# A change to a kernel

A Trainium2 kernel in raw Bass. Each change is traced through the code before it is run; then its result is given, and at the end why.

## The inputs

From the reference program:

~~~python
kernel_name = 'mk_early_fusion_d1_tok_img768_r4_2a2ab4'
~~~

The reference program's inputs, by name, type and shape:

~~~text
x: float32 [32, 3, 96, 96]
txt: float32 [32, 128, 192]
L0_tok_ln1_g: float32 [768]
L0_tok_ln1_b: float32 [768]
L0_tok_W_lin: float32 [768, 192]
L0_tok_b_lin: float32 [192]
L0_tok_ln2_g: float32 [192]
L0_tok_ln2_b: float32 [192]
L0_tok_pos_embedding: float32 [1, 37, 192]
L0_tok_cls_token: float32 [1, 1, 192]
L0_attn_Wq: float32 [192, 192]
L0_attn_bq: float32 [192]
L0_attn_Wk: float32 [192, 192]
L0_attn_bk: float32 [192]
L0_attn_Wv: float32 [192, 192]
L0_attn_bv: float32 [192]
L0_ffn_ln1_g: float32 [192]
L0_ffn_ln1_b: float32 [192]
L0_ffn_in_w: float32 [576, 192]
L0_ffn_in_b: float32 [576]
L0_ffn_out_w: float32 [192, 192]
L0_ffn_out_b: float32 [192]
L0_ffn_mlp_w1: float32 [192, 768]
L0_ffn_mlp_b1: float32 [768]
L0_ffn_mlp_w2: float32 [768, 192]
L0_ffn_mlp_b2: float32 [192]
L0_ffn_ln2_g: float32 [192]
L0_ffn_ln2_b: float32 [192]
L0_ffn_gate_w: float32 [4, 192]
L0_ffn_gate_b: float32 [4]
L0_ffn_exp_w1: float32 [4, 192, 768]
L0_ffn_exp_b1: float32 [4, 768]
L0_ffn_exp_w2: float32 [4, 768, 192]
L0_ffn_exp_b2: float32 [4, 192]
~~~

## The kernel

This version passes the check below. Parts that the changes do not touch are left out, as marked.

~~~python
from contextlib import ExitStack
import numpy as np
import concourse.bass as bass
from concourse import mybir
F32 = mybir.dt.float32
F32R = mybir.dt.float32r
ALU = mybir.AluOpType
ACT = mybir.ActivationFunctionType
AX_X = mybir.AxisListType.X
P = 128
B = 32
NPATCH = 36
NIMG = NPATCH + 1
NTXT = 128
S = NIMG + NTXT
D = 192
DA = D + 1
PD = 768
HID = 768
NH = 12
HD = D // NH
# ... lines 22 to 24 left out
KP = PD // P
KH = HID // P
KD = (128, 64)
KA = (128, 65)
EPS = 1e-5
TB = 120
TG = 4
GT = TB * TG
GROUPS = B * S // GT
assert GROUPS * GT == B * S
# ... lines 35 to 43 stand in the diff
class Steps:
    def __init__(self, sem, eng):
        self.sem, self.eng, self.base, self.k = sem, eng, 0, 0
    def at(self, base):
        self.base, self.k = base, 0
    def link(self, ins):
        self.k += 1
        ins.then_inc(self.sem, 1)
        self.eng.wait_ge(self.sem, self.base + self.k)
    def link_aggregate(self, ins, pad):
        self.link(ins)
        self.eng.memset(pad, 0.0)
def build_program(nc, a, out):
    ctx = ExitStack()
    def sem(name):
        return ctx.enter_context(nc.semaphore(name))
    def sb(stack, name, shape, dt=F32):
        return stack.enter_context(nc.sbuf_tensor(name, shape, dt))
    h1d = nc.dram_tensor("h1_scratch", [B, S, D], F32, kind="Internal").ap()
    x1d = nc.dram_tensor("x1_scratch", [B, S, D], F32, kind="Internal").ap()
    PS = ctx.enter_context(nc.psum_tensor("PS", [P, 8, 512], F32))
# ... lines 65 to 73 left out
    one = ExitStack()
    consts = sb(one, "consts", [P, width(CONST_COLS)])
    AT = sb(one, "AT", [P, 2, DA])
    XP = sb(one, "XP", [P, PD])
    XN = sb(one, "XN", [P, PD])
    XNT = sb(one, "XNT", [P, KP, P])
# ... lines 80 to 82 left out
    XA = sb(one, "XA", [P, 3, DA])
    XM = sb(one, "XM", [P, 2, DA])
    image_of = sb(one, "image_of", [P, 2])
    XAT = sb(one, "XAT", [P, 2, 2, D])
    GS = sb(one, "GS", [P, 2, 2, DA])
    T1 = sb(one, "T1", [P, 2, 2, D])
    PM = sb(one, "PM", [P, 2, 2, D])
    U = sb(one, "U", [P, 3, D])
    Z = sb(one, "Z", [P, 3, D])
# ... lines 92 to 104 stand in the diff
    ow = sb(one, "ow", [P, 2, D])
    rec = sb(one, "rec", [P, 3, NH])
    CN = sb(one, "CN", [P, 3, D])
    CNT = sb(one, "CNT", [P, 2, 3 * P])
    st = sb(one, "st", [P, 5, 3, 6])
    mv = sb(one, "mv", [P, 5, 3, 2])
    ve = sb(one, "ve", [P, 5, 3])
# ... lines 112 to 115 left out
    lnp_rep = sb(setup, "lnp_rep", [P, KP, P])
    fb_rep = sb(setup, "fb_rep", [P, 2, P])
    vbT = sb(setup, "vbT", [P, 2, P])
    setup_consts = sb(setup, "setup_consts", [P, width(SETUP_COLS)])
    setup.close()
    runs = {}
    for tensor, cols in ((setup_consts, SETUP_COLS), (consts, CONST_COLS)):
        at = 0
        for name, shape in cols:
            n = int(np.prod(shape))
# ... lines 126 to 132 stand in the diff
    PT = sb(one, "PT", [P, 6, 3, 2 * D])
    H1 = sb(one, "H1", [P, 3, D])
    X1 = sb(one, "X1", [P, 3, D])
    rb2 = sb(one, "rb2", [1, NF, D])
    rw1 = sb(one, "rw1", [P, NF, 2, HID])
    rw2 = sb(one, "rw2", [P, NF, KH, D])
    one.close()
    two = ctx
# ... lines 141 to 184 left out
    pool_step = sem("pool_step")
# ... lines 186 to 196 left out
    lin_ps = sem("lin_ps")
    h1_ready = sem("h1_ready")
    h1_stored = sem("h1_stored")
    u_ready = sem("u_ready")
    ub_ready = sem("ub_ready")
    z_ready = sem("z_ready")
    zT_ps = sem("zT_ps")
# ... lines 204 to 210 stand in the diff
    max_ready = sem("max_ready")
    prob_ready = sem("prob_ready")
    probT_ps = sem("probT_ps")
    probT_dve_ready = sem("probT_dve_ready")
    probT_act_ready = sem("probT_act_ready")
    ctxT_ps = sem("ctxT_ps")
# ... lines 217 to 223 left out
    x1_ready = sem("x1_ready")
# ... lines 225 to 244 left out
    down_ps = sem("down_ps")
    down_read = sem("down_read")
    var2_ready = sem("var2_ready")
    rstd2_ready = sem("rstd2_ready")
    z2_ready = sem("z2_ready")
    acc_init = sem("acc_init")
# ... lines 251 to 257 stand in the diff
        src = PS[:, 4 + g % 2, 0:3 * P]
        dst = PT[:, 3 * r + c, :, :]
        if t < 2:
            return dst[:, :, D * t:D * t + P], src.rearrange("p (h q) -> p h q", h=3)
        return dst.rearrange("p h (b q) -> p h b q", b=2)[:, :, :, P:D], src.rearrange("p (h b q) -> p h b q", h=3, b=2)
    UPS = NF * KH
# ... lines 264 to 274 left out
    def bc(ap, n):
        return ap.rearrange("(o d) -> o d", o=1).to_broadcast([n, ap.shape[-1]])
    @block.sync
    def _(sp):
# ... lines 279 to 286 left out
        for k in range(2):
            sp.dma_start(ow[64 * k:P, k, :], a["out_wT"][P * k:P * k + KD[k], :]).then_inc(const_in, 16)
        load_pair(0)
        def store_tile(i, src, dst, done):
            sp.dma_start(dst[bass.ds(2 * i, 2), NIMG:S, :].rearrange("b p d -> p b d"), src[:, 0:2, :]).then_inc(done, 16)
            for b in range(2):
                sp.dma_start(dst[bass.ds(2 * i + b, 1), 0:NIMG, :].rearrange("o n d -> (o n) d"),
                             src[64 * b:64 * b + NIMG, 2, :]).then_inc(done, 16)
# ... lines 295 to 299 left out
        def x1_store(i):
            sp.wait_ge(x1_ready, i + 1)
            store_tile(i, X1, x1d, x1_stored)
        pair(0, True)
        nvec = [0]
        def vec(dst, src):
            sp.dma_start(dst, src).then_inc(vec_in, 16)
# ... lines 307 to 337 left out
        def rows(t, n):
            return t.rearrange("b s d -> (b s) d")[bass.ds(n * GT, GT), :].rearrange("(a p) d -> p a d", p=TB)
        def load_x(n):
            sp.dma_start(X[:, :, :], rows(x1d, n)).then_inc(x_in, 16)
        def load_hh(n):
            sp.dma_start(HH[:, :, :], rows(h1d, n)).then_inc(hh_in, 16)
        def group(n, x_load, hh_load):
# ... lines 345 to 351 left out
            sp.dma_start(rows(out, n), ACC[:, :, :]).then_inc(out_stored, 16)
# ... lines 353 to 363 left out
    def _(pool):
        nc.gpsimd.memset(XP[:, :], 0.0).then_inc(zeroed, 1)
        nc.gpsimd.memset(ow[0:64, 1, :], 0.0)
        nc.gpsimd.memset(ident[:, :], 0.0).then_inc(ident_ready, 1)
        pool.wait_ge(ident_ready, 1)
        nc.gpsimd.affine_select(out=ident[:, :], in_=ident[:, :], compare_op=ALU.not_equal, fill=1.0, base=0,
# ... lines 370 to 375 stand in the diff
        nc.gpsimd.memset(VX[:, 0, :, :, HD:HD + 1], 1.0)
        nc.gpsimd.memset(VX[:, 1, :, :, :], 0.0).then_inc(vx_zeroed, 1)
        pool.wait_ge(vx_zeroed, 1)
        for half in range(2):
            own = VX[64 * half:64 * half + NIMG, 1, :, :, HD:HD + 1].rearrange("p b (g s r) e -> p (b g) s r e", s=2, r=2)
# ... lines 381 to 387 stand in the diff
            nc.gpsimd.tensor_tensor(rs[:, k - 1, 0:n], ve[:, k - 1, 0:n], eps_half[:, 0:n], ALU.pow).then_inc(rstd_ready, 1)
        def pre(j, x1_before):
            for k, n in ((1, 1), (2, 1), (3, 3)):
                rstd(j * 5, k, n)
            pool.wait_ge(xa_ready, j + 1)
            nc.gpsimd.tensor_tensor(XM[:, :, :], XA[:, 2, :].unsqueeze(1).to_broadcast([P, 2, DA]),
                                    image_of[:, :].unsqueeze(2).to_broadcast([P, 2, DA]), ALU.mult).then_inc(xm_ready, 1)
# ... lines 395 to 397 left out
            if x1_before is not None:
                pool.wait_ge(x1_ready, x1_before)
            for t in range(3):
                last = nc.gpsimd.tensor_tensor(UB[:, t, :], U[:, t, :], ob[:, :], ALU.add)
            last.then_inc(ub_ready, 1)
        pre(0, None)
        with pool.Fori(0, PAIRS - 1) as i:
            pre(i + 1, i + 1)
# ... lines 406 to 415 stand in the diff
        def gates_and_acc(n):
            pool.wait_ge(ldiff_ready, n + 1)
            nc.gpsimd.tensor_tensor(lex[:, :, :], euler[:, :, :], ldf[:, :, :], ALU.pow).then_inc(lexp_ready, 1)
            pool.wait_ge(hh_in, n * 16 + 16)
            pool.wait_ge(out_stored, n * 16 + 1)
            nc.gpsimd.tensor_tensor(ACC[:, :, :], X2[:, :, :], HH[:, :, :], ALU.add).then_inc(acc_init, 1)
# ... lines 422 to 427 left out
    def _(act):
        def copy(dst, src, scale=1.0):
            return nc.scalar.activation(dst, src, ACT.Copy, scale=scale)
        act.wait_ge(setup_ps, 1)
        copy(AT[:, 0, :], PS[:, 0, 0:DA], float(D) ** -0.5)
        copy(AT[0:65, 1, :], PS[0:65, 0, DA:2 * DA], float(D) ** -0.5).then_inc(setup_act, 1)
# ... lines 434 to 436 left out
        def transposed(dst, bank, rows, ready):
            copy(dst[:, 0, :, :], PS[:, bank, 0:2 * D].rearrange("p (b c) -> p b c", b=2))
            copy(dst[0:rows, 1, :, :], PS[0:rows, bank + 1, 0:2 * D].rearrange("p (b c) -> p b c", b=2)).then_inc(ready, 1)
        def exps(i, u):
# ... lines 441 to 443 left out
            for c in range(3):
                for r in range(2):
                    to = r * (NTXT + 64)
                    last = nc.scalar.activation(PX[:, u % 2, c, to:to + S], PS[:, 2 * (u % 2) + r, c * S:(c + 1) * S], ACT.Exp,
                                                bias=nb[:, u, 3 * r + c:3 * r + c + 1], scale=HEAD_SCALE)
# ... lines 449 to 460 left out
        def lin_mat(j, step):
            dst, w = ((GS, DA), (T1, D), (PM, D))[step]
            for b in range(2):
                act.wait_ge(lin_mat_ps, j * 6 + 2 * step + b + 1)
                copy(dst[:, b, 0, 0:w], PS[:, 6 + b, 0:w])
                copy(dst[0:65, b, 1, 0:w], PS[0:65, 6 + b, w:2 * w]).then_inc(lin_mat_ready, 1)
        def zT(j):
# ... lines 468 to 484 stand in the diff
            copy(CT[:, 0:2, P * b:P * b + P], src[:, :, 0:P])
            copy(CT[:, 0:2, 2 * P + 64 * b:2 * P + 64 * b + 64], src[:, :, P:D]).then_inc(ctxT_ready, 1)
        def w1_high(f):
            if f == 0:
                act.wait_ge(v_ready, PAIRS)
                act.wait_ge(ub_ready, PAIRS)
# ... lines 491 to 496 left out
        def body(i, j):
# ... lines 498 to 513 left out
            pre or w1_high(2)
            pre and lin_mat(j, 1)
            pre and lin_mat(j, 2)
            core and exps(i, 5)
            core and probsT(i, 13)
            core and contextsT(i, 0)
            core and probsT(i, 15, 17)
# ... lines 521 to 528 stand in the diff
        body(PAIRS - 1, None)
        act.wait_ge(x1_ready, PAIRS)
        nc.scalar.activation(ones[:, :], ident[:, 0:TB], ACT.Copy, scale=0.0, bias=1.0).then_inc(phase_done, 1)
        act.wait_ge(phase_done, 3)
        w2_high(0)
        w1_high(NF - 1)
        for f in range(1, NF):
            w2_high(f)
        def split_high(n, which):
            act.wait_ge(actT_ps, n * 2 + which + 1)
            if which == 0:
                copy(XH[:, which, :], PS[:, 0, 0:GT])
                copy(XS[0:64, which, :], PS[0:64, 1, 0:GT]).then_inc(actT_hi, 1)
                return
            for k, high in ((0, XH[:, which, :]), (1, XS[0:64, which, :])):
                for to in (ZF[0:KD[k], k, :], high):
                    last = nc.scalar.activation(to, PS[0:KD[k], k, 0:GT], ACT.Identity,
                                                bias=b2c[0:KD[k], k:k + 1], scale=g2c[0:KD[k], k:k + 1])
            last.then_inc(actT_hi, 1)
        def gelus(base, slot, at, ms=range(KH)):
            for m in ms:
                act.wait_ge(up_ps, base + m + 1)
                act.wait_ge(hid_ready, base + m + 1)
                nc.scalar.activation(GF[:, m % 3, :], PS[:, 2 + m % 2, 0:GT], ACT.Gelu,
                                     bias=b1c[:, slot, m:m + 1], scale=1.0).then_inc(gelu_ready, 1)
                if high_by_act(slot, m):
                    act.wait_ge(gelu_ready, base + m + 1 + 2)
                    copy(GH[:, at, m, :], GF[:, m % 3, :]).then_inc(high_ready, 1)
        def group(n, more):
# ... lines 558 to 561 left out
            for turn, slot in list(enumerate(order(more)))[1:]:
# ... lines 563 to 567 left out
        gelus(0, 0, 0)
        split_high(0, 1)
        with act.Fori(0, GROUPS - 1) as n:
            group(n, True)
        group(GROUPS - 1, False)
    @block.vector
    def _(dve):
# ... lines 575 to 584 stand in the diff
        cp(fb_rep[0:64, 1, :], fb[0:64, 1:2].to_broadcast([64, P])).then_inc(setup_dve, 1)
# ... lines 586 to 605 stand in the diff
        setup_steps = steps.k
        def stats(j, k, src, n, wide=False):
            for t in range(2 if wide else n):
                last = nc.vector.bn_stats(st[:, k - 1, t, :], src(t))
            steps.link_aggregate(last, pad[:, 0:1])
            for t in range(n):
                last = nc.vector.bn_aggr(mv[:, k - 1, t, :], st[:, k - 1, 0:2, :] if wide else st[:, k - 1, t, :])
            steps.link(last)
            ts(ve[:, k - 1, 0:n], mv[:, k - 1, 0:n, 1], EPS, None, ALU.add).then_inc(var_ready, 1)
        def normed(j, k, src, dst, n):
            dve.wait_ge(rstd_ready, j * 5 + k)
            for t in range(n):
                last = ts(dst(t), src(t), mv[:, k - 1, t, 0:1], rs[:, k - 1, t:t + 1], ALU.subtract, ALU.mult)
# ... lines 619 to 624 left out
        def token_stats(j):
            dve.wait_ge(tok_ps, j + 1)
            steps.link(tt(Y[:, :], PS[:, 6, 0:D], lin_bias[:, :], ALU.add))
            stats(j, 2, lambda t: Y[:, :], 1)
        def tokens(j):
            dve.wait_ge(rstd_ready, j * 5 + 2)
            steps.link(stt(Y2[:, :], Y[:, :], mv[:, 1, 0, 0:1], g2m[:, :], ALU.subtract, ALU.mult))
            steps.link(stt(H[:, 2, :], Y2[:, :], rs[:, 1, 0:1], b2m[:, :], ALU.mult, ALU.add))
# ... lines 633 to 636 left out
        def lin_out(j):
            dve.wait_ge(lin_ps, j + 1)
            dve.wait_ge(h1_stored, j * 48 + 1)
            tt(H1[:, 0:2, :], PS[:, 6, 0:2 * D].rearrange("p (t d) -> p t d", t=2), H[:, 0:2, :], ALU.add)
            tt(H1[:, 2, :], PS[:, 7, 0:D], H[:, 2, :], ALU.add).then_inc(h1_ready, 1)
# ... lines 642 to 649 left out
        def z_low(j):
            dve.wait_ge(zT_high, j + 1)
            tt(ZL[:, :], PS[:, 6, 0:2 * D], ZH[:, :].bitcast(F32), ALU.subtract)
            tt(ZS[64:P, :], PS[0:64, 7, 0:2 * D], ZS[0:64, :].bitcast(F32), ALU.subtract).then_inc(zT_ready, 1)
        def z_out(j):
            normed(j, 5, lambda t: U[:, t, :], lambda t: Z[:, t, :], 3).then_inc(z_ready, 1)
        def values(j):
            dve.wait_ge(v_ps, j + 1)
            cp(VX[:, 0, :, :, 0:HD], PS[:, 6, 0:2 * D].rearrange("p (b h e) -> p b h e", b=2, h=NH))
            for half in range(2):
                dst = VX[64 * half:64 * half + NIMG, 1, :, :, 0:HD].rearrange("p b (g s r) e -> p (b g) s r e", s=2, r=2)[:, :, half]
                src = PS[0:NIMG, 7, 0:2 * D].rearrange("p (g s f) -> p g s f", g=6, s=2)[:, :, half, :]
                last = cp(dst, src.rearrange("p g (r e) -> p g r e", r=2))
            last.then_inc(v_ready, 1)
        def maxima(i, u):
            dve.wait_ge(score_ps, i * 6 + u + 1)
            src = PS[:, 2 * (u % 2):2 * (u % 2) + 2, 0:3 * S].rearrange("p a (s k) -> p a s k", s=3)
            steps.link(nc.vector.tensor_reduce(mx[:, u, :].rearrange("p (a s) -> p a s", a=2), src, AX_X, ALU.max))
            ts(nb[:, u, :], mx[:, u, :], -HEAD_SCALE, None, ALU.mult).then_inc(max_ready, 1)
        def probsT(i, *gs):
# ... lines 670 to 675 stand in the diff
            cp(CT[:, 2, 0:2 * P].rearrange("p (b q) -> p b q", b=2), src[:, :, 0:P])
            cp(CT[:, 2, 2 * P:3 * P].rearrange("p (b q) -> p b q", b=2), src[:, :, P:D]).then_inc(ctxT2_ready, 1)
        def contexts(i):
            for t in range(3):
                dve.wait_ge(ctx_ps, i * 3 + t + 1)
                src = PS[:, 3 + t, 0:NH * 32].rearrange("p (h e) -> p h e", h=NH)
                steps.link(nc.vector.reciprocal(rec[:, t, :], src[:, :, HD]))
                tt(CN[:, t, :].rearrange("p (h e) -> p h e", h=NH), src[:, :, 0:HD],
                   rec[:, t, :].unsqueeze(2).to_broadcast([P, NH, HD]), ALU.mult).then_inc(ctx_ready, 1)
        def normedT(i):
            dve.wait_ge(cnT_ps, i + 1)
            cp(CNT[:, 0, :], PS[:, 0, 0:3 * P])
            cp(CNT[:, 1, :], PS[:, 1, 0:3 * P]).then_inc(cnT_ready, 1)
        def x1_out(i):
# ... lines 690 to 697 stand in the diff
                last = tt(w1r[:, f, 2 * k + 1, :], rw1[:, f, k, :], w1r[:, f, 2 * k, :].bitcast(F32), ALU.subtract)
            last.then_inc(w1lo_ready, 1)
        def w2_low(f):
            dve.wait_ge(w2hi_ready, f + 1)
            tt(w2r[:, f, :, D:2 * D], rw2[:, f, :, :], w2r[:, f, :, 0:D].bitcast(F32), ALU.subtract).then_inc(w2lo_ready, 1)
        def body(i, j):
            core, pre = i is not None, j is not None
# ... lines 705 to 725 left out
            core and maxima(i, 5)
            pre and u_stats(j, j if core else None)
            core and probsT(i, 14)
            pre and z_out(j)
            core and probsT(i, 16)
            core and contextsT(i)
# ... lines 732 to 738 stand in the diff
        before = steps.base + steps.k
        N_STEPS = 22
        with dve.Fori(0, PAIRS - 1) as i:
            steps.at(before + i * N_STEPS)
            body(i, i + 1)
            assert steps.k == N_STEPS, steps.k
        steps.at(before + (PAIRS - 1) * N_STEPS)
        body(PAIRS - 1, None)
        steps.at(steps.base + steps.k)
        steps.link(nc.vector.memset(b2r[:, :, :].bitcast(F32), 0.0))
# ... lines 749 to 751 left out
        steps.link(cp(b2r[0:1, :, :], rb2[:, :, :]))
        tt(b2r[32:33, :, :], rb2[:, :, :], b2r[0:1, :, :].bitcast(F32), ALU.subtract)
        for k in range(2):
            steps.link(cp(gwr[:, 2 * k, :], gwf[:, k, :]))
            tt(gwr[:, 2 * k + 1, :], gwf[:, k, :], gwr[:, 2 * k, :].bitcast(F32), ALU.subtract)
# ... lines 757 to 764 left out
        def split_low(n, which):
            dve.wait_ge(actT_hi, n * 2 + which + 1)
            full = (ZF[:, 0, :], ZF[0:64, 1, :]) if which else (PS[:, 0, 0:GT], PS[0:64, 1, 0:GT])
            tt(XL[:, which, :], full[0], XH[:, which, :].bitcast(F32), ALU.subtract)
            tt(XS[64:P, which, :], full[1], XS[0:64, which, :].bitcast(F32), ALU.subtract).then_inc(actT_ready, 1)
# ... lines 770 to 772 left out
        def hidden(base, slot, at, ms=range(KH)):
            for m in ms:
# ... lines 775 to 777 left out
                else:
                    dve.wait_ge(gelu_ready, base + m + 1 + 2)
                    steps.link(cp(GH[:, at, m, :], GF[:, m % 3, :]))
                tt(GL[:, at, m, :], GF[:, m % 3, :], GH[:, at, m, :].bitcast(F32),
                   ALU.subtract).then_inc(hid_ready, 1)
        def accumulate(base, slot):
            for t in range(TG):
                dve.wait_ge(down_ps, base + t + 1)
                w = comb[:, t, slot - 1:slot]
                steps.link(stt(ACC[:, t, :], PS[0:TB, 4 + t, 0:D], w, ACC[:, t, :], ALU.mult, ALU.add))
                last = stt(ACC[:, t, :], PS[0:TB, 4 + t, D:2 * D], w, ACC[:, t, :], ALU.mult, ALU.add)
                last.then_inc(down_read, 1)
                if slot == NF - 1 and t == TG - 1:
                    dve.wait_ge(down_read, base + TG + 4)
                    cp(den[:, 0:1], den[:, 1:2]).then_inc(out_ready, 1)
        def mlp_out(base):
            for t in range(TG):
                dve.wait_ge(down_ps, base + t + 1)
            steps.link(tt(X2[:, :, :], PS[0:TB, 4:8, 0:D], X[:, :, :], ALU.add))
            steps.link(tt(X2[:, :, :], PS[0:TB, 4:8, D:2 * D], X2[:, :, :], ALU.add))
# ... lines 798 to 800 left out
            steps.link_aggregate(last, pad[:, 0:1])
            for t in range(TG):
                last = nc.vector.bn_aggr(mv2[:, t, :], st2[:, t, :])
            steps.link(last)
            ts(ve2[:, :], mv2[:, :, 1], EPS, None, ALU.add).then_inc(var2_ready, 1)
        def x2_normed(n):
            dve.wait_ge(rstd2_ready, n + 1)
            for t in range(TG):
                last = ts(Z2[:, t, :], X2[:, t, :], mv2[:, t, 0:1], rs2[:, t:t + 1], ALU.subtract, ALU.mult)
            last.then_inc(z2_ready, 1)
        def gate_logits(n):
            dve.wait_ge(gate_ps, n + 1)
            steps.link(tt(lg[:, :, :], PS[0:TB, 0, GT:GT + TG * NE].rearrange("p (t e) -> p t e", t=TG),
                          gbb[0:TB, :].unsqueeze(1).to_broadcast([TB, TG, NE]), ALU.add))
            nc.vector.tensor_reduce(top[:, :], lg[:, :, :], AX_X, ALU.max)
            for t in range(TG):
                lj = lg[:, t, :].unsqueeze(1).to_broadcast([TB, NE, NE])
                le = lg[:, t, :].unsqueeze(2).to_broadcast([TB, NE, NE])
                tt(gtm[:, t, :, :], lj, le, ALU.is_gt)
                last = tt(eqm[:, t, :, :], lj, le, ALU.is_equal)
            steps.link(last)
            tt(ldf[:, :, :], lg[:, :, :], top[:, :].unsqueeze(2).to_broadcast([TB, TG, NE]), ALU.subtract).then_inc(ldiff_ready, 1)
        def gate_weights(n):
            steps.link(tt(eqm[:, :, :, :], eqm[:, :, :, :],
                          tri[0:TB, :, :].unsqueeze(1).to_broadcast([TB, TG, NE, NE]), ALU.mult))
            steps.link(tt(gtm[:, :, :, :], gtm[:, :, :, :], eqm[:, :, :, :], ALU.add))
            steps.link(nc.vector.tensor_reduce(rank[:, :, :], gtm[:, :, :, :], AX_X, ALU.add))
            dve.wait_ge(lexp_ready, n + 1)
            steps.link(stt(gex[:, :, :], rank[:, :, :], 2.0, lex[:, :, :], ALU.is_lt, ALU.mult))
            steps.link(nc.vector.tensor_reduce(den[:, :], gex[:, :, :], AX_X, ALU.add))
            steps.link(nc.vector.reciprocal(den[:, :], den[:, :]))
            steps.link(tt(comb[:, :, :], gex[:, :, :], den[:, :].unsqueeze(2).to_broadcast([TB, TG, NE]), ALU.mult))
# ... lines 833 to 864 left out
        first = steps.base + steps.k
# ... lines 866 to 868 left out
        with dve.Fori(0, GROUPS - 1) as n:
            steps.at(first + n * N2)
            highs_before[0], highs[0] = first_highs + n * n_highs, 0
            group(n, True)
            assert steps.k == N2, steps.k
        steps.at(first + (GROUPS - 1) * N2)
# ... lines 875 to 877 left out
    def _(pe):
        def mm(o, l, r, start=True, stop=True):
            return nc.tensor.matmul(o, l, r, start=start, stop=stop)
        def tr(o, x, rows=P):
            return nc.tensor.transpose(o, x, ident[0:rows, 0:rows])
        pe.wait_ge(const_in, NCONST * 16)
        pe.wait_ge(ident_ready, 2)
        for m in range(2):
            for k in range(2):
                last = mm(PS[0:KA[m], 0, m * DA:(m + 1) * DA], wka[0:KD[k], k, P * m:P * m + KA[m]], wqa[0:KD[k], k, :], k == 0, k == 1)
        last.then_inc(setup_ps, 1)
        pe.wait_ge(setup_dve, 1)
# ... lines 890 to 898 stand in the diff
        pe.wait_ge(setup_dve, 2)
        tr(PS[:, 5, 0:P], vb[:, 0:P])
        tr(PS[:, 5, P:2 * P], vb[:, 64:D]).then_inc(setup_ps, 1)
        pe.wait_ge(setup_act, 2)
        for k in range(2):
            last = mm(PS[:, 6, 0:D], vbT[:, k, :], ow[:, k, :], k == 0, k == 1)
        last.then_inc(setup_ps, 1)
        pe.wait_ge(attn_const_ready, 1)
        def transpose_set(x, bank, rows, ps):
            for k in range(2):
                w = rows[k]
                o = PS[0:w, bank + k, 0:2 * D].rearrange("p (b c) -> p b c", b=2)
                for b in range(2):
                    tr(o[:, b, 0:P], x[:, b, P * k:P * k + w])
                last = tr(o[:, :, P:D], x[:, 2, P * k:P * k + w])
            last.then_inc(ps, 1)
# ... lines 915 to 928 stand in the diff
                        else:
                            for b in range(2):
                                last = mm(PS[64 * b:64 * b + 64, bank, col + at:col + at + n], q[:, D * b + P:D * b + D],
                                          k[:, D * b + key:D * b + key + n])
            last.then_inc(score_ps, 1)
        def transpose_probs(i, u, cs=range(3)):
# ... lines 935 to 946 left out
        def patches_T(j, core):
# ... lines 948 to 950 left out
            for k in range(KP):
                last = tr(PS[:, 6 + k // 4, P * (k % 4):P * (k % 4) + P], XN[:, P * k:P * k + P])
            last.then_inc(xnT_ps, 1)
        def patch_tokens(j):
            pe.wait_ge(xnT_ready, j + 1)
            for k in range(KP):
                last = mm(PS[:, 6, 0:D], XNT[:, k, :], wlin[:, k, :], k == 0, k == KP - 1)
# ... lines 958 to 961 left out
        def lin_gram(j):
            pe.wait_ge(xaT_ready, j + 1)
            pe.wait_ge(xm_ready, j + 1)
            for b in range(2):
                for m in range(2):
                    o = PS[0:KA[m], 6 + b, m * DA:(m + 1) * DA]
                    mm(o, XA[:, b, P * m:P * m + KA[m]], XA[:, b, :], True, False)
                    last = mm(o, XM[:, b, P * m:P * m + KA[m]], XM[:, b, :], False, True)
                last.then_inc(lin_mat_ps, 1)
        def lin_product(j, step):
            for b in range(2):
                pe.wait_ge(lin_mat_ready, j * 6 + 2 * step + b + 1)
                for m in range(2):
                    for k in range(2):
                        l = (GS[0:KA[k], b, k, P * m:P * m + KA[m]], AT[0:KA[k], k, P * m:P * m + KA[m]])[step]
                        r = (wva[0:KA[k], k, :], T1[0:KA[k], b, k, :])[step]
                        last = mm(PS[0:KA[m], 6 + b, m * D:(m + 1) * D], l, r, k == 0, k == 1)
                last.then_inc(lin_mat_ps, 1)
        def lin_tokens(j):
            for b in range(2):
                pe.wait_ge(lin_mat_ready, j * 6 + 5 + b)
                for k in range(2):
                    mm(PS[:, 6, b * D:(b + 1) * D], XAT[0:KA[k], k, b, 0:P], PM[0:KA[k], b, k, :], k == 0, k == 1)
            for b in range(2):
                for k in range(2):
                    last = mm(PS[64 * b:64 * b + 64, 7, 0:D], XAT[0:KA[k], k, b, P:D], PM[0:KA[k], b, k, :], k == 0, k == 1)
            last.then_inc(lin_ps, 1)
        def z_T(j):
            pe.wait_ge(z_ready, j + 1)
            transpose_set(Z, 6, KD, zT_ps)
        def split_product(o, ws, cols, weights_stay, first_of=None):
            zh, zl, zs = (cols(t) for t in (ZH, ZL, ZS))
            parts = ((ws[:, 0], zh), (ws[:, 1], zh), (ws[:, 0], zl), (ws[:, 2], zs), (ws[:, 3], zs))
            for n, (w, z) in enumerate(parts):
                if n == 2 and first_of is not None:
                    pe.wait_ge(zT_ready, first_of + 1)
                last = mm(o, *((w, z) if weights_stay else (z, w)), n == 0, n == 4)
            return last
        def queries_keys(j, ms):
# ... lines 1001 to 1011 stand in the diff
                last = split_product(PS[0:64, 7, b * D:(b + 1) * D], wvr, lambda t: t[:, D * b + P:D * b + D], False)
            last.then_inc(v_ps, 1)
        def contexts_T(i, b):
            if b == 0:
                pe.wait_ge(v_ready, i + 1)
                pe.wait_ge(probT_act_ready, i * 9 + 6)
                pe.wait_ge(probT_dve_ready, i * 9 + 6)
            for c in range(3):
# ... lines 1020 to 1024 left out
                for k in range(2):
                    for j in range(4):
                        half, r = j // 2, j % 2
                        last = mm(PS[32 * j:32 * j + 32, bank, col:col + D], VX[:, k, b, 4 * c + j, :],
                                  PT[:, 3 * r + c, half if k == 0 else 2, D * b:D * b + D], k == 0, k == 1)
# ... lines 1030 to 1036 left out
                last.then_inc(ctx_ps, 1)
        def normed_T(i):
            for t in range(3):
                pe.wait_ge(ctx_ready, i * 3 + t + 1)
                for k in range(2):
                    last = tr(PS[:, k, P * t:P * t + P], CN[:, t, 64 * k:64 * k + P])
            last.then_inc(cnT_ps, 1)
# ... lines 1044 to 1050 stand in the diff
        def body(i, j):
            core, pre = i is not None, j is not None
            core and scores(i, 0)
            core and values(i)
            core and scores(i, 1)
            pre and patches_T(j, core)
            core and transpose_probs(i, 0, (0, 1))
# ... lines 1058 to 1070 left out
            pre and lin_product(j, 0)
            pre and lin_product(j, 1)
            pre and lin_tokens(j)
            core and scores(i, 5)
            core and transpose_probs(i, 4)
            core and contexts_T(i, 0)
            core and transpose_probs(i, 5)
# ... lines 1078 to 1086 stand in the diff
            body(i, i + 1)
        body(PAIRS - 1, None)
        def transpose_group(x, ps):
            for t in range(TG):
                for k in range(2):
                    last = tr(PS[0:KD[k], k, TB * t:TB * t + TB], x[:, t, P * k:P * k + KD[k]], TB)
            last.then_inc(ps, 1)
        def up(base, slot, ms=range(KH)):
            which = int(slot > 0)
            xh, xl, xs = XH[:, which, :], XL[:, which, :], XS[:, which, :]
            for m in ms:
                o = PS[:, 2 + m % 2, 0:GT]
                w = w1r[:, slot, :, P * m:P * m + P]
                pe.wait_ge(gelu_ready, base + m + 1)
                mm(o, w[:, 0, :], xh, True, False)
                mm(o, w[:, 0, :], xl, False, False)
                mm(o, w[:, 1, :], xh, False, False)
                mm(o, w[:, 2, :], xs, False, False)
                mm(o, w[:, 3, :], xs, False, True).then_inc(up_ps, 1)
        def down(base, up_base, slot, at):
            for t in range(TG):
# ... lines 1108 to 1110 left out
                pe.wait_ge(down_read, base + t + 1)
                for k in range(KH):
                    mm(bank[:, 0:2 * D], GH[:, at, k, TB * t:TB * t + TB], w2r[:, slot, k, :], k == 0, False)
                    mm(bank[:, 0:D], GL[:, at, k, TB * t:TB * t + TB], w2r[:, slot, k, 0:D], False, False)
                mm(bank[:, 0:D], ones[:, :], b2r[:, slot, :], False, True).then_inc(down_ps, 1)
        def gate(n):
            pe.wait_ge(actT_ready, n * 2 + 2)
            for t in range(TG):
                o = PS[0:TB, 0, GT + NE * t:GT + NE * t + NE]
                cols = slice(TB * t, TB * t + TB)
                mm(o, XH[:, 1, cols], gwr[:, 0, :], True, False)
                mm(o, XL[:, 1, cols], gwr[:, 0, :], False, False)
                mm(o, XH[:, 1, cols], gwr[:, 1, :], False, False)
                mm(o, XS[:, 1, cols], gwr[:, 2, :], False, False)
                last = mm(o, XS[:, 1, cols], gwr[:, 3, :], False, True)
# ... lines 1126 to 1161 left out
_RENAMED = {
    "txt": "txt", "lnp_g": "L0_tok_ln1_g", "lnp_b": "L0_tok_ln1_b", "W_lin": "L0_tok_W_lin", "b_lin": "L0_tok_b_lin",
    "ln2_g": "L0_tok_ln2_g", "ln2_b": "L0_tok_ln2_b", "pos": "L0_tok_pos_embedding", "cls": "L0_tok_cls_token",
    "Wq": "L0_attn_Wq", "bq": "L0_attn_bq", "Wk": "L0_attn_Wk", "bk": "L0_attn_bk", "bv": "L0_attn_bv",
    "f1_g": "L0_ffn_ln1_g", "f1_b": "L0_ffn_ln1_b", "in_b": "L0_ffn_in_b", "out_b": "L0_ffn_out_b",
    "mlp_w1": "L0_ffn_mlp_w1", "mlp_b1": "L0_ffn_mlp_b1", "mlp_w2": "L0_ffn_mlp_w2", "mlp_b2": "L0_ffn_mlp_b2",
    "f2_g": "L0_ffn_ln2_g", "f2_b": "L0_ffn_ln2_b", "gate_b": "L0_ffn_gate_b",
    "exp_w1": "L0_ffn_exp_w1", "exp_b1": "L0_ffn_exp_b1", "exp_w2": "L0_ffn_exp_w2", "exp_b2": "L0_ffn_exp_b2",
}
_TRANSPOSED = {"WvT": "L0_attn_Wv", "in_wT": "L0_ffn_in_w", "out_wT": "L0_ffn_out_w", "gate_wT": "L0_ffn_gate_w"}
def attention_constants(np_, v):
    f = np_.zeros
# ... lines 1174 to 1180 stand in the diff
        c["b2m"][64 * b:64 * b + NIMG] = v["pos"][0, 0:NIMG]
        c["clsb"][64 * b + 1:64 * b + NIMG] = v["ln2_b"]
        c["clsb"][64 * b] = v["cls"].reshape(-1)
    for k in range(2):
        rows, n = slice(128 * k, 128 * k + KD[k]), KD[k]
        for name, w, bias in (("wqa", "Wq", "bq"), ("wka", "Wk", "bk")):
            c[name][0:n, k, 0:D], c[name][0:n, k, D] = v[w][rows], v[bias][rows]
# ... lines 1188 to 1200 stand in the diff
    import numpy as _np
    import concourse.bacc as _bacc
    from concourse import mybir as _mybir
    from concourse.bass_utils import run_bass_kernel_spmd as _run
# ... lines 1205 to 1219 stand in the diff
        arrays[f"in_{name}"] = v
        args[name] = nc.dram_tensor(f"in_{name}", v.shape, _mybir.dt.from_np(v.dtype), kind="ExternalInput").ap()
    out = nc.dram_tensor("out", (32, 165, 192), _mybir.dt.from_np(_np.dtype("float32")), kind="ExternalOutput").ap()
    build_program(nc, args, out)
    r = _run(nc, [arrays], core_ids=[0])
    return r.results[0]["out"]
~~~

## The check

Each version is built for the chip and then run in the instruction-level simulator with its race detector on. The run must end, and the outputs must be finite and agree with the reference within bounds. A version can fail by a data race, a semaphore race, a deadlock, NaN or inf, wrong values, a read of memory that it has not written, or a refusal by the build. The simulator fills memory that was never written with NaN and refuses most reads of bytes that still belong to an earlier tile. The race detector takes semaphore waits and drains, with what follows from them, as order. Queue order serves between TensorE's matmuls and transposes, except in the row-tile case below; on another engine it does not order a compute instruction's write after an earlier compute instruction's read, whatever the distance. It also counts as data races, when nothing orders them, two engines on one PSUM bank and 32-partition quadrant, reads included; two matmuls from different row tiles of one tiling mode into one bank and quadrant; and two Pool instructions in which different Q7 cores both read or both write the same 16 partitions, the cores being counted from each operand's start partition. A wait on an engine's compute instruction covers its earlier compute instructions. Most reads of SBUF or PSUM bytes last written under another tensor's name are refused, padding included.

## Change 1, to the kernel above

~~~diff
--- before.py
+++ after.py
@@ -35,9 +35,13 @@
 PXW = NTXT + 64 + S
 TILE_OF = (0, 2, 1)
 HEAD_SCALE = float(HD) ** -0.5
-SETUP_COLS = (("wqa", (2, DA)), ("wka", (2, DA)), ("wqk", (2, 6, NH // 3, 32)), ("wv", (2, D)), ("fg", (2,)), ("fb", (2,)),
+QK_COLS = list(range(0, 128)) + list(range(D, D + 128)) + [w * D + 128 + 32 * half + e for half in range(2) for w in range(2)
+                                                           for e in range(32)]
+HEAD_IN = [4 * half + 2 * c + r if c < 2 else 8 + 2 * half + r for c in range(3) for half in range(2) for r in range(2)]
+V_COLS = [h * HD + e for h in HEAD_IN for e in range(HD)]
+SETUP_COLS = (("wqa", (2, DA)), ("wka", (2, DA)), ("wqk", (2, 3, P)), ("wv", (2, D)), ("fg", (2,)), ("fb", (2,)),
               ("lnp_g", (KP,)), ("lnp_b", (KP,)), ("clsb", (D,)))
-CONST_COLS = (("wlin", (KP, D)), ("lin_bias", (D,)), ("g2m", (D,)), ("b2m", (D,)), ("qkb", (6,)), ("vb", (D,)), ("wva", (2, D)),
+CONST_COLS = (("wlin", (KP, D)), ("lin_bias", (D,)), ("g2m", (D,)), ("b2m", (D,)), ("qkb", (3,)), ("vb", (D,)), ("wva", (2, D)),
               ("ob", (D,)))
 def width(cols):
     return sum(int(np.prod(shape)) for _, shape in cols)
@@ -92,13 +96,14 @@
     ZH = sb(one, "ZH", [P, 2 * D], F32R)
     ZL = sb(one, "ZL", [P, 2 * D], F32R)
     ZS = sb(one, "ZS", [P, 2 * D], F32R)
-    wqkr = sb(one, "wqkr", [P, 4, 6, P], F32R)
+    wqkr = sb(one, "wqkr", [P, 4, 3, P], F32R)
     wvr = sb(one, "wvr", [P, 4, D], F32R)
     UB = sb(one, "UB", [P, 3, D])
-    parity = sb(one, "parity", [P, 2])
-    qb = sb(one, "qb", [P, 3, 2])
-    Q = sb(one, "Q", [P, 3, 2, 2 * D])
-    K = sb(one, "K", [P, 3, 2 * D])
+    head_at = sb(one, "head_at", [P, 4], mybir.dt.int32)
+    own = sb(one, "own", [P, 4])
+    qb = sb(one, "qb", [P, 6])
+    Q = sb(one, "Q", [P, 6, 2 * D])
+    K = sb(one, "K", [P, 2, 2 * D])
     VX = sb(one, "VX", [P, 2, 2, NH, 32])
     PX = sb(one, "PX", [P, 2, 3, PXW])
     CT = sb(one, "CT", [P, 3, 3 * P])
@@ -126,7 +131,7 @@
             runs[name] = tensor[:, at:at + n]
             at += n
     wlin = runs["wlin"].rearrange("p (k d) -> p k d", k=KP)
-    wqk = runs["wqk"].rearrange("p (k m j e) -> p k m j e", k=2, m=6, j=NH // 3)
+    wqk = runs["wqk"].rearrange("p (k m e) -> p k m e", k=2, m=3)
     wqa, wka, wv, wva = (runs[name].rearrange("p (k d) -> p k d", k=2) for name in ("wqa", "wka", "wv", "wva"))
     lnp_g, lnp_b, fg, fb = (runs[name] for name in ("lnp_g", "lnp_b", "fg", "fb"))
     lin_bias, g2m, b2m, clsb, qkb, vb, ob = (runs[name] for name in ("lin_bias", "g2m", "b2m", "clsb", "qkb", "vb", "ob"))
@@ -204,7 +209,8 @@
     zT_high = sem("zT_high")
     zT_ready = sem("zT_ready")
     qk_ps = sem("qk_ps")
-    qk_ready = sem("qk_ready")
+    q_ready = sem("q_ready")
+    k_ready = sem("k_ready")
     v_ps = sem("v_ps")
     v_ready = sem("v_ready")
     score_ps = sem("score_ps")
@@ -251,7 +257,7 @@
     out_ready = sem("out_ready")
     out_stored = sem("out_stored")
     def qk_bank(m):
-        return 6 + (m + 1) % 2 if m else 2
+        return (2, 7, 6)[m]
     def probT_views(g):
         u, c = g // 3, g % 3
         t, r = TILE_OF[u // 2], u % 2
@@ -370,6 +376,7 @@
                                 pattern=[[-1, P]], channel_multiplier=1).then_inc(ident_ready, 1)
         nc.gpsimd.memset(eps_half[:, :], -0.5).then_inc(pool_step, 1)
         nc.gpsimd.memset(XA[:, :, D:DA], 1.0).then_inc(pool_step, 1)
+        nc.gpsimd.iota(head_at[:, :], [[-HD, 4]], base=64, channel_multiplier=1).then_inc(pool_step, 1)
         nc.gpsimd.memset(image_of[:, :], 0.0)
         nc.gpsimd.memset(PX[:, :, :, S:NTXT + 64], 0.0).then_inc(pool_step, 1)
         nc.gpsimd.memset(VX[:, 0, :, :, HD + 1:32], 0.0)
@@ -381,7 +388,7 @@
             nc.gpsimd.memset(own[:, :, half], 1.0)
             last = nc.gpsimd.memset(image_of[64 * half:64 * half + NIMG, half:half + 1], 1.0)
         last.then_inc(pool_step, 1)
-        pool.wait_ge(pool_step, 4)
+        pool.wait_ge(pool_step, 5)
         pool.wait_ge(attn_const_ready, 1)
         def rstd(base, k, n):
             pool.wait_ge(var_ready, base + k)
@@ -406,10 +413,10 @@
         pool.wait_ge(x1_ready, PAIRS)
         nc.gpsimd.memset(euler[:, :, :], float(np.e)).then_inc(phase_done, 1)
         nc.gpsimd.memset(tri[:, :, :], 1.0).then_inc(pool_step, 1)
-        pool.wait_ge(pool_step, 5)
+        pool.wait_ge(pool_step, 6)
         nc.gpsimd.affine_select(out=tri[:, :, :], in_=tri[:, :, :], compare_op=ALU.is_gt, fill=0.0, base=0,
                                 pattern=[[1, NE], [-1, NE]], channel_multiplier=0).then_inc(pool_step, 1)
-        pool.wait_ge(pool_step, 6)
+        pool.wait_ge(pool_step, 7)
         def rstd2(n):
             pool.wait_ge(var2_ready, n + 1)
             nc.gpsimd.tensor_tensor(rs2[:, :], ve2[:, :], eps_half[0:TB, 0:TG], ALU.pow).then_inc(rstd2_ready, 1)
@@ -468,17 +475,15 @@
             act.wait_ge(zT_ps, j + 1)
             copy(ZH[:, :], PS[:, 6, 0:2 * D])
             copy(ZS[0:64, :], PS[0:64, 7, 0:2 * D]).then_inc(zT_high, 1)
-        def qk(j, ms):
-            for m in ms:
-                act.wait_ge(qk_ps, j * 6 + m + 1)
-                src = PS[:, qk_bank(m), 0:2 * D]
-                if m % 2 == 0:
-                    for r in range(2):
-                        last = nc.scalar.activation(Q[:, m // 2, r, :], src, ACT.Identity, bias=qb[:, m // 2, r:r + 1],
-                                                    scale=parity[:, r:r + 1])
-                else:
-                    last = nc.scalar.activation(K[:, m // 2, :], src, ACT.Identity, bias=qkb[:, m:m + 1], scale=1.0)
-                last.then_inc(qk_ready, 1)
+        def queries(j, r):
+            for v in (r, 2 + r, 4 + r):
+                m = 0 if v < 4 else 2
+                act.wait_ge(qk_ps, j * 3 + (1, 0, 2)[m])
+                if m == 2:
+                    act.wait_ge(k_ready, j * 2 + 1)
+                last = nc.scalar.activation(Q[:, v, :], PS[:, qk_bank(m), 0:2 * D], ACT.Identity,
+                                            bias=qb[:, v:v + 1], scale=own[:, v % 4:v % 4 + 1])
+            last.then_inc(q_ready, 1)
         def contextsT(i, b):
             act.wait_ge(ctxT_ps, i * 2 + b + 1)
             src = PS[:, 2 * b, 0:2 * D].rearrange("p (c q) -> p c q", c=2)
@@ -521,8 +526,8 @@
             core and contextsT(i, 1)
             pre or w1_high(3)
             pre and zT(j)
-            pre and qk(j, (0, 1))
-            pre and qk(j, (2, 3, 4, 5))
+            pre and queries(j, 0)
+            pre and queries(j, 1)
         body(None, 0)
         with act.Fori(0, PAIRS - 1) as i:
             body(i, i + 1)
@@ -575,10 +580,9 @@
         steps = Steps(dve_step, dve)
         tt, ts, cp = nc.vector.tensor_tensor, nc.vector.tensor_scalar, nc.vector.tensor_copy
         stt = nc.vector.scalar_tensor_tensor
-        for j in range(4):
-            for r in range(2):
-                last = nc.vector.memset(parity[32 * j:32 * j + 32, r:r + 1], float(j % 2 == r))
-        steps.link(last)
+        dve.wait_ge(pool_step, 5)
+        steps.link(ts(head_at[:, :], head_at[:, :], 63, None, ALU.bitwise_and))
+        steps.link(ts(own[:, :], head_at[:, :], HD, None, ALU.is_lt))
         dve.wait_ge(const_in, NCONST * 16)
         cp(lnp_rep[:, :, :], lnp_b[:, :].unsqueeze(2).to_broadcast([P, KP, P]))
         cp(fb_rep[:, 0, :], fb[:, 0:1].to_broadcast([P, P]))
@@ -586,20 +590,20 @@
         tt(b2m[:, :], b2m[:, :], clsb[:, :], ALU.add)
         dve.wait_ge(setup_ps, 3)
         tt(lin_bias[:, :], lin_bias[:, :], PS[:, 2, 0:D], ALU.add)
-        tt(qkb[:, :], qkb[:, :], PS[:, 3, 0:6], ALU.add)
+        tt(qkb[:, :], qkb[:, :], PS[:, 3, 0:3], ALU.add)
         tt(vb[:, :], vb[:, :], PS[:, 4, 0:D], ALU.add).then_inc(setup_dve, 1)
         for k in range(KP):
             ts(wlin[:, k, :], wlin[:, k, :], lnp_g[:, k:k + 1], None, ALU.mult)
         for k in range(2):
-            qk_all = wqk[:, k, :, :, :].rearrange("p m j e -> p m (j e)")
-            for to, w in ((wqkr, qk_all), (wvr, wv[:, k, :])):
+            for to, w in ((wqkr, wqk[:, k, :, :]), (wvr, wv[:, k, :])):
                 steps.link(ts(to[:, 2 * k], w, fg[:, k:k + 1], None, ALU.mult))
                 stt(to[:, 2 * k + 1], w, fg[:, k:k + 1], to[:, 2 * k].bitcast(F32), ALU.mult, ALU.subtract)
         dve.wait_ge(setup_ps, 5)
         steps.link(tt(ob[:, :], ob[:, :], PS[:, 6, 0:D], ALU.add))
-        dve.wait_ge(pool_step, 4)
-        tt(qb[:, :, :], qkb[:, :].rearrange("p (c w) -> p c w", w=2)[:, :, 0:1].to_broadcast([P, 3, 2]),
-           parity[:, :].unsqueeze(1).to_broadcast([P, 3, 2]), ALU.mult)
+        dve.wait_ge(pool_step, 5)
+        ts(qb[:, 0:4], own[:, :], qkb[:, 0:1], None, ALU.mult)
+        ts(qb[:, 4:6], own[:, 0:2], qkb[:, 2:3], None, ALU.mult)
+        nc.vector.memset(K[:, 1, :], 0.0)
         nc.vector.memset(mx[:, 0, 0:1], 0.0).then_inc(h1_stored, 1)
         nc.vector.memset(mx[:, 0, 1:2], 0.0).then_inc(x1_stored, 1)
         nc.vector.memset(mx[:, 0, 2:3], 0.0).then_inc(attn_const_ready, 1)
@@ -670,6 +674,11 @@
             for g in gs:
                 dve.wait_ge(probT_ps, i * 18 + g + 1)
                 cp(*probT_views(g)).then_inc(probT_dve_ready, 1)
+        def keys(j, m):
+            dve.wait_ge(qk_ps, j * 3 + (0, 3, 2)[m])
+            for src, to in (((slice(0, P), K[:, 0, :]),), ((slice(32, 64), K[0:32, 1, :]), (slice(96, P), K[64:96, 1, :])))[m - 1]:
+                last = tt(to, PS[src, qk_bank(m), 0:2 * D], qkb[src, m:m + 1].to_broadcast([src.stop - src.start, 2 * D]), ALU.add)
+            last.then_inc(k_ready, 1)
         def contextsT(i):
             dve.wait_ge(ctxT_ps, i * 2 + 2)
             src = PS[:, 1, 0:2 * D].rearrange("p (b q) -> p b q", b=2)
@@ -690,8 +699,8 @@
             dve.wait_ge(proj_ps, i + 1)
             dve.wait_ge(ub_ready, i + 1)
             dve.wait_ge(x1_stored, i * 48 + 1)
-            tt(X1[:, 0:2, :], PS[:, 2, 0:2 * D].rearrange("p (t d) -> p t d", t=2), UB[:, 0:2, :], ALU.add)
-            tt(X1[:, 2, :], PS[:, 3, 0:D], UB[:, 2, :], ALU.add).then_inc(x1_ready, 1)
+            tt(X1[:, 0:2, :], PS[:, 3, 0:2 * D].rearrange("p (t d) -> p t d", t=2), UB[:, 0:2, :], ALU.add)
+            tt(X1[:, 2, :], PS[:, 4, 0:D], UB[:, 2, :], ALU.add).then_inc(x1_ready, 1)
         def w1_low(f):
             dve.wait_ge(w1hi_ready, f + 1)
             for k in range(2):
@@ -732,7 +741,9 @@
             pre or w1_low(2)
             pre and z_low(j)
             core and contexts(i)
+            pre and keys(j, 2)
             core and normedT(i)
+            pre and keys(j, 1)
             pre or w1_low(3)
             core and x1_out(i)
         body(None, 0)
@@ -890,9 +901,9 @@
         for k in range(KP):
             last = mm(PS[:, 2, 0:D], lnp_rep[:, k, :], wlin[:, k, :], k == 0, k == KP - 1)
         last.then_inc(setup_ps, 1)
-        for m in range(6):
+        for m in range(3):
             for k in range(2):
-                mm(PS[:, 3, m:m + 1], wqk[0:KD[k], k, m, :, :], fb[0:KD[k], k:k + 1], k == 0, k == 1)
+                mm(PS[:, 3, m:m + 1], wqk[0:KD[k], k, m, :], fb[0:KD[k], k:k + 1], k == 0, k == 1)
         for k in range(2):
             last = mm(PS[:, 4, 0:D], fb_rep[0:KD[k], k, :], wv[0:KD[k], k, :], k == 0, k == 1)
         last.then_inc(setup_ps, 1)
@@ -915,14 +926,16 @@
         def scores(i, u):
             t = TILE_OF[u // 2]
             if u == 0:
-                pe.wait_ge(qk_ready, i * 6 + 6)
+                pe.wait_ge(q_ready, i * 2 + 1)
+                pe.wait_ge(k_ready, i * 2 + 2)
             if u == 1:
+                pe.wait_ge(q_ready, i * 2 + 2)
                 pe.wait_ge(max_ready, i * 6 + 1)
             for c in range(3):
                 for half in range(2):
                     rows = slice(64 * half, 64 * half + 64)
                     bank, col = 2 * (u % 2) + half, c * S
-                    q, k = Q[rows, c, u % 2, :], K[rows, c, :]
+                    q, k = Q[rows, 2 * c + u % 2, :], K[rows, c // 2, :]
                     for at, key, n in ((0, 0, S),) if half == 0 else ((0, P, NIMG), (NIMG, 0, NTXT)):
                         if t < 2:
                             last = mm(PS[:, bank, col + at:col + at + n], q[:, D * t:D * t + P], k[:, D * t + key:D * t + key + n])
@@ -1001,11 +1014,10 @@
             for m in ms:
                 if m == 0:
                     pe.wait_ge(zT_high, j + 1)
-                if m >= 3:
-                    pe.wait_ge(qk_ready, j * 6 + m - 1)
                 split_product(PS[:, qk_bank(m), 0:2 * D], wqkr[:, :, m, :], lambda t: t[:, :], True, j if m == 0 else None).then_inc(qk_ps, 1)
         def values(j):
-            pe.wait_ge(qk_ready, j * 6 + 6)
+            pe.wait_ge(q_ready, j * 2 + 2)
+            pe.wait_ge(k_ready, j * 2 + 2)
             for b in range(2):
                 split_product(PS[:, 6, b * D:(b + 1) * D], wvr, lambda t: t[:, D * b:D * b + P], False)
             for b in range(2):
@@ -1044,7 +1056,7 @@
         def project(i):
             pe.wait_ge(cnT_ready, i + 1)
             for t in range(3):
-                o = PS[:, 2, t * D:(t + 1) * D] if t < 2 else PS[:, 3, 0:D]
+                o = PS[:, 3, t * D:(t + 1) * D] if t < 2 else PS[:, 4, 0:D]
                 for k in range(2):
                     last = mm(o, CNT[:, k, P * t:P * t + P], ow[:, k, :], k == 0, k == 1)
             last.then_inc(proj_ps, 1)
@@ -1078,9 +1090,9 @@
             core and contexts_T(i, 1)
             pre and z_T(j)
             core and contexts(i)
-            pre and queries_keys(j, (0, 1))
+            pre and queries_keys(j, (0, 2))
             core and normed_T(i)
-            pre and queries_keys(j, (2, 3, 4, 5))
+            pre and queries_keys(j, (1,))
             core and project(i)
         body(None, 0)
         with pe.Fori(0, PAIRS - 1) as i:
@@ -1174,7 +1186,7 @@
     c = {name: f((128,) + shape, np_.float32) for name, shape in SETUP_COLS + CONST_COLS}
     c["wlin"][:] = v["W_lin"].reshape(KP, 128, D).transpose(1, 0, 2)
     c["lnp_g"][:], c["lnp_b"][:] = v["lnp_g"], v["lnp_b"]
-    for name, source in (("lin_bias", v["b_lin"]), ("vb", v["in_b"][2 * D:3 * D]), ("ob", v["out_b"])):
+    for name, source in (("lin_bias", v["b_lin"]), ("vb", v["in_b"][2 * D:3 * D][V_COLS]), ("ob", v["out_b"])):
         c[name][:] = source
     for b in range(2):
         c["g2m"][64 * b + 1:64 * b + NIMG] = v["ln2_g"]
@@ -1188,13 +1200,11 @@
         c["wva"][0:n, k] = v["WvT"][rows]
         for at in range(0, 128, n):
             to = slice(at, at + n)
-            c["wv"][to, k] = v["in_wT"][rows, 2 * D:3 * D]
+            c["wv"][to, k] = v["in_wT"][rows, 2 * D:3 * D][:, V_COLS]
             c["fg"][to, k], c["fb"][to, k] = v["f1_g"][rows], v["f1_b"][rows]
-            for which in range(2):
-                c["wqk"][to, k, which::2, :, 0:HD] = v["in_wT"][rows, which * D:(which + 1) * D].reshape(n, 3, 4, HD)
+            c["wqk"][to, k] = v["in_wT"][rows][:, QK_COLS].reshape(n, 3, 128)
     c["wva"][64, 1] = v["bv"]
-    for j in range(4):
-        c["qkb"][32 * j:32 * j + HD] = v["qk_b"][j]
+    c["qkb"][:] = v["in_b"][QK_COLS].reshape(3, 128).T
     return [np_.ascontiguousarray(np_.concatenate([c[name].reshape(128, -1) for name, _ in cols], axis=1))
             for cols in (SETUP_COLS, CONST_COLS)]
 def kernel(**inputs):
@@ -1205,15 +1215,15 @@
     nc = _bacc.Bacc("TRN2", target_bir_lowering=False, num_devices=1)
     laid = {name: _np.ascontiguousarray(inputs[source]) for name, source in _RENAMED.items()}
     laid |= {name: _np.ascontiguousarray(_np.asarray(inputs[source]).T) for name, source in _TRANSPOSED.items()}
+    laid["out_wT"] = _np.ascontiguousarray(laid["out_wT"][V_COLS])
     for name in ("lnp_g", "lnp_b", "mlp_b1"):
         laid[name] = _np.ascontiguousarray(laid[name].reshape(-1, 128).T)
     laid["exp_b1"] = _np.ascontiguousarray(laid["exp_b1"].reshape(4, -1, 128).transpose(2, 0, 1))
-    laid["qk_b"] = _np.ascontiguousarray(laid["in_b"][0:384].reshape(2, 3, 4, 16).transpose(2, 3, 1, 0)).reshape(4, 16, 6)
     x = _np.asarray(inputs["x"]).reshape(32, 3, 6, 16, 6, 16)
     laid["patches"] = _np.ascontiguousarray(x.transpose(0, 2, 4, 3, 5, 1)).reshape(32, 36, 768)
     laid["setup_const"], laid["attn_const"] = attention_constants(_np, laid)
     for name in ("lnp_g", "lnp_b", "W_lin", "b_lin", "ln2_g", "ln2_b", "pos", "cls", "Wq", "bq", "Wk", "bk", "bv", "f1_g", "f1_b",
-                 "in_b", "out_b", "WvT", "in_wT", "qk_b"):
+                 "in_b", "out_b", "WvT", "in_wT"):
         del laid[name]
     arrays, args = {}, {}
     for name, v in laid.items():
~~~

### Trace

1. Hunks in order.
- Constants: `QK_COLS`, `HEAD_IN`, `V_COLS` appear; `wqk` becomes (2,3,128), `qkb` (3,).
- Buffers: `wqkr` halves, `parity` goes, `head_at` (int32) and `own` arrive, `qb` is [P,6], `Q` [P,6,384], `K` [P,2,384].
- `wqk` view is reshaped; `qk_ready` splits into `q_ready` and `k_ready`; `qk_bank` returns 2, 7, 6.
- Pool: one `iota` with a `pool_step` increment; its waits go 4→5, 5→6, 6→7.
- ScalarE: `queries(j, r)` replaces `qk`.
- VectorE: mask setup, `qb`, memset of `K[:, 1, :]`, new `keys`; `x1_out` reads banks 3 and 4.
- TensorE: three setup products instead of six, new waits in `scores` and `values`, order (0, 2) then (1,), `project` into banks 3 and 4.
- Host: permuted `wv`, `vb`, `out_wT`, `wqk`, `qkb`; `qk_b` dropped.

2. Which heads land where? `QK_COLS` block 0 is q columns 0..127 (heads 0–7), block 1 is k columns 0..127. Block 2 holds q heads 8, 9 at rows 0:32, k heads 8, 9 at 32:64, q heads 10, 11 at 64:96, k heads 10, 11 at 96:128. `keys(j, 2)` copies PSUM rows 32:64 to `K[0:32, 1]` and 96:128 to `K[64:96, 1]`, so k sits opposite q. The other rows of `K[:, 1]` come from the VectorE memset.

3. Is the mask right? `iota` gives 64 + p − 16v, from 16 at p=0, v=3 to 191 at p=127, v=0, never negative. AND 63 leaves (p − 16v) mod 64, and `is_lt` 16 selects p mod 64 in [16v, 16v+16). So v=1 picks head 1 in the lower half and head 5 in the upper. For v=4, `v % 4` is 0: rows 0:16 (head 8) and 64:80 (head 10). v=5 gives heads 9 and 11. The k rows of block 2 are multiplied by zero, with `qb` zero there too.
The AND is on int32 input and output, where the Trainium skill says the lane is raw bits and an immediate is a raw pattern. The code passes the integer 63; how the builder encodes it is not printed.

4. Does the order of heads agree to the end? `scores` uses `Q[rows, 2 * c + u % 2]` and `K[rows, c // 2]`. At c=0, half=1, r=1: v=1, upper half, head 5. `HEAD_IN` for that place is 4+0+1 = 5. At c=2, half=1, r=0: v=4, head 10; the list gives 8+2 = 10. `contexts_T` reads `VX` head 4c+j with j = 2·half + r, the same enumeration as `HEAD_IN`. `wv` columns and `vb` are permuted by `V_COLS`, and so are the rows of `out_wT`. The setup product `vbT`·`ow` therefore still sums matching pairs, and the permutation cancels.

5. Setup order. VectorE now starts with `dve.wait_ge(pool_step, 5)`. Could Pool be waiting on VectorE? Pool's five increments come from eps_half, XA, iota, PX and the last `image_of` memset; the printed waits before them are on Pool's own semaphores, and `attn_const_ready` is waited afterwards. No cycle. The iota is increment 3, so 5 covers it. The sixth increment follows `x1_ready` of all pairs. `head_at` to `own` is guarded by `steps.link` twice. `setup_steps = steps.k` adapts. `keys` adds no link, so `N_STEPS = 22` still agrees. Pool's local name `own` in the VX loop is local to its function and does not touch the tensor seen by ScalarE.

6. Operands. `tt(to, PS[src...], qkb[src...])` has one PSUM and one SBUF input, both starting at partition 32 or 96, 32 rows each, with outputs at 0 or 64; inputs share the quadrant. The `qb` instructions use an SBUF scalar at partition 0 with an input at partition 0. `wqkr[:, :, m, :]` indexed at n gives [128,128]. All are legal, and no tensor grows except `own`, `head_at` and the `qb` fringe, below what `wqkr` frees.

7. `qk_ps` per trip: m=0 gives 3j+1, m=2 gives 3j+2, m=1 gives 3j+3. `queries` waits (1, 0, 2)[m]: 1 for bank 2, 2 for bank 6. `keys` waits 2 for m=2 and 3 for m=1. For j=0 these are 1, 2, 3; for j=5, 16, 17, 18. They match.

8. Bank 6: VectorE reads rows 32:64 and 96:128 while ScalarE reads all rows; two reads in one quadrant are a collision. ScalarE waits `k_ready, j * 2 + 1`, raised by the last read of `keys(j, 2)`, which VectorE issues first. That orders them. TensorE's m=2 write to bank 6 follows m=0, which waits `zT_ready` at n=2, after both engines finished with z in banks 6 and 7. Bank 7 for m=1 is covered likewise, and VectorE alone reads it.

9. Bank 2: m=0 overwrites what `contextsT(i, 1)` read on ScalarE. `zT_high` is incremented later on that engine, and it is waited. The next write, `scores(i, 1)`, waits `q_ready, i * 2 + 2`, after all six reads. `values` rewrites banks 6 and 7 after `q_ready` 2j+2 and `k_ready` 2j+2.

10. Banks 3 and 4 in `project`: `contexts` left data there, and VectorE's reads end in `ctx_ready`, waited three times in `normed_T`. After `x1_out` reads them, `scores(i, 1)` rewrites bank 3 behind `max_ready, i * 6 + 1`, a later VectorE instruction. Does bank 4, now read later than before, have cover? Its next writer is `transpose_probs`, whose wait is in left-out lines; it transposes exps that ScalarE makes from `nb`, which comes after `x1_out` on VectorE. The dataflow demands that chain.

11. SBUF reuse. `Q` is rewritten after `qk_ps`, which follows `scores(i, 5)` on TensorE; `K` the same. The memset of `K[:, 1]` and the first `keys` write have many linked waits between them in `body(None, 0)`. `scores(i, 0)` reads v = 0, 2, 4, covered by `q_ready` 2i+1, while `queries(j, 1)` writes v = 1, 3, 5, other bytes.

12. Cycle check for one trip. VectorE: z_low, contexts, keys 2, normedT, keys 1, x1_out. TensorE: z_T, contexts, m=0, m=2, normed_T, m=1, project. Each wait points at something already issued upstream. ScalarE's `queries(j, 0)` needs keys 2, which needs only m=2. No cycle.

13. Phase two reuses the addresses of `one`, and `wqkr` and `K` shrink by about 7.5 KiB, so later tensors move down under it. `w1_high` runs during the last body behind `v_ready` and `ub_ready`. If `w1r` were placed first, its slots 0–3 (48 KiB) would end near `ZS`, before `wqkr`, in dead tensors. Slot 4 may now reach `UB`, but `w1_high(NF - 1)` follows `phase_done, 3`. The phase-two allocations and the calls that load into them are left out, so this place stays open without a printed fault.

14. Weighing: no printed line gives a race, a stall or a wrong head. The riskiest new access is ScalarE's read of bank 6 beside VectorE's, closed by `act.wait_ge(k_ready, j * 2 + 1)`. The remaining doubt is the shifted overlay and the encoding of 63. A pass is forecast.

Verdict before the run: it passes the check (chance of passing: 79 in 100).

### Result

The version passed the check. It also gave the right result on a Trainium2 chip.

## Why change 1 passed

A near version failed with a data race:

~~~text
PsumBankConflict: PSUM bank conflict (core 0): PE WRITE(PS) and the earlier PE WRITE(PS) both use PSUM bank 0, partitions 0-31, and nothing orders them: the earlier instruction is PE instruction #94 and engine PE is only synchronized with PE instructions through #93. PSUM collision: two Tensor Engine matmuls from different row tiles (stationary operands at SBUF partitions 0 and 64, tiling mode 64x128) write the same PSUM bank quadrant (partitions 0-127 and 0-127) without ordering. The PE array runs different row tiles of one tiling mode concurrently; on trn2 this is NRT error 1004 (PSUM_COLLISION) at 4 or more fp32 columns per matmul and silently wrong sums at 1-2 columns.
[cut]
~~~

From that version to this one (the hunks that bear on the fault; 6 others are left out):

~~~diff
--- before.py
+++ after.py
@@ -36,5 +36,8 @@
 TILE_OF = (0, 2, 1)
 HEAD_SCALE = float(HD) ** -0.5
-QK_COLS = list(range(0, 128)) + list(range(D, D + 128)) + list(range(128, D)) + list(range(D + 128, 2 * D))
+QK_COLS = list(range(0, 128)) + list(range(D, D + 128)) + [w * D + 128 + 32 * half + e for half in range(2) for w in range(2)
+                                                           for e in range(32)]
+HEAD_IN = [4 * half + 2 * c + r if c < 2 else 8 + 2 * half + r for c in range(3) for half in range(2) for r in range(2)]
+V_COLS = [h * HD + e for h in HEAD_IN for e in range(HD)]
 SETUP_COLS = (("wqa", (2, DA)), ("wka", (2, DA)), ("wqk", (2, 3, P)), ("wv", (2, D)), ("fg", (2,)), ("fb", (2,)),
               ("lnp_g", (KP,)), ("lnp_b", (KP,)), ("clsb", (D,)))
@@ -671,8 +676,8 @@
                 cp(*probT_views(g)).then_inc(probT_dve_ready, 1)
         def keys(j, m):
-            src, to = ((slice(0, P), K[:, 0, :]), (slice(64, P), K[0:64, 1, :]))[m // 2]
             dve.wait_ge(qk_ps, j * 3 + (0, 3, 2)[m])
-            tt(to, PS[src, qk_bank(m), 0:2 * D], qkb[src, m:m + 1].to_broadcast([src.stop - src.start, 2 * D]),
-               ALU.add).then_inc(k_ready, 1)
+            for src, to in (((slice(0, P), K[:, 0, :]),), ((slice(32, 64), K[0:32, 1, :]), (slice(96, P), K[64:96, 1, :])))[m - 1]:
+                last = tt(to, PS[src, qk_bank(m), 0:2 * D], qkb[src, m:m + 1].to_broadcast([src.stop - src.start, 2 * D]), ALU.add)
+            last.then_inc(k_ready, 1)
         def contextsT(i):
             dve.wait_ge(ctxT_ps, i * 2 + 2)
@@ -927,8 +932,9 @@
                 pe.wait_ge(q_ready, i * 2 + 2)
                 pe.wait_ge(max_ready, i * 6 + 1)
-            for c, half in ((0, 0), (1, 0), (2, 0), (1, 1), (0, 1), (2, 1)):
-                    rows = slice(64 * (c % 2), 64 * (c % 2) + 64)
+            for c in range(3):
+                for half in range(2):
+                    rows = slice(64 * half, 64 * half + 64)
                     bank, col = 2 * (u % 2) + half, c * S
-                    q, k = Q[rows, c // 2, 2 * half + u % 2, :], K[rows, c // 2, :]
+                    q, k = Q[rows, 2 * c + u % 2, :], K[rows, c // 2, :]
                     for at, key, n in ((0, 0, S),) if half == 0 else ((0, P, NIMG), (NIMG, 0, NTXT)):
                         if t < 2:
~~~

The easiest place to break was `scores`. Each call writes two banks, `bank, col = 2 * (u % 2) + half, c * S`, with stationary operands that are 64-row slices. `rows = slice(64 * half, 64 * half + 64)` ties the row tile to the bank: for even u, bank 0 is fed only from partitions 0–63 and bank 1 only from 64–127; banks 2 and 3 likewise for odd u.

The near version took `rows = slice(64 * (c % 2), 64 * (c % 2) + 64)` but kept the bank on `half`. Its first two turns, (0, 0) and (1, 0), both write bank 0, from partitions 0 and 64, in different columns. The message names bank 0, tiles 0 and 64, mode 64x128; that these two turns are the pair is likely, since only PE #94 is named.

The rule is in the message and the PSUM page: different row tiles of one tiling mode may not write one bank and quadrant at once, and matmul queue order does not help.

Fixing `rows` alone was not enough. The near version packed heads 8–11 into 64 rows. The new `QK_COLS`, with the two slices in `keys`, puts heads 10 and 11 at partitions 64–95, so c=2, half=1 also takes its stationary operand from the upper row tile.

The trace in hindsight. The forecast was right, but no step tested row tile against bank: step 4 quotes `Q[rows, 2 * c + u % 2]` for head order only. Steps 7–9 soundly close the bank 6 risk.

Step 6 is false: "both starting at partition 32 or 96" misses `keys(j, 1)`, partitions 0–127; and "the `qb` fringe" does not grow, 3×2 = 6 values before and 6 after. Step 9's wait is right, but its "all six reads" are not all of bank 2: bank 2 gets four (v < 4), bank 6 two.

Step 10 leaned on "left-out lines" for bank 4; the printed `pe.wait_ge(max_ready, i * 6 + 1)` in `scores(i, 1)`, issued before `transpose_probs(i, 0, (0, 1))`, closes it. Step 13 guessed at the overlay. The result settles that and the encoding of 63.

To carry over. When a change re-lays heads over partitions for matmuls that use half the rows, list each matmul's stationary start partition beside its PSUM bank, and check that no bank and quadrant is written from two row tiles of one tiling mode without a wait or an explicit drain between them.
